# A change to a kernel

A Trainium2 kernel in Tile for eight cores. Each change is traced through the code before it is run; then its result is given, and at the end why.

## The reference

~~~python
import numpy as np
import jax
import jax.numpy as jnp
def _softmax(x, axis=-1):
    return jax.nn.softmax(x, axis=axis)
def _gelu(x):
    return jax.nn.gelu(x, approximate=True)
def _silu(x):
    return jax.nn.silu(x)
def _sigmoid(x):
    return jax.nn.sigmoid(x)
def _layernorm(x, axis=-1, eps=1e-05):
    m = jnp.mean(x, axis=axis, keepdims=True)
    v = jnp.var(x, axis=axis, keepdims=True)
    return (x - m) / jnp.sqrt(v + eps)
def _scatter_add(tgt, idx, src, axis=0):
    return tgt.at[idx].add(src)
def _segment_sum(src, seg, n):
    return jax.ops.segment_sum(src, seg, n)
kernel_name = 'mk_adj_ffn_d1_adj_r2_e3c1ee'
def setup_float32(seed: int=0):
    np.random.seed(seed)
    _w = jnp.asarray
    def _rec_inputs():
        import jax
        import jax.numpy as jnp
        _gk = jax.random.key(0)
        x = -0.0002928 + 1 * jax.random.normal(jax.random.fold_in(_gk, 1), (16, 512, 128), jnp.float32)
        _w = (1.0 + jnp.arange(512, dtype=jnp.float32)) ** (-0.5)
        _w = _w / _w.mean()
        _pij = jnp.clip(0.00390625 * _w[:, None] * _w[None, :], 0.0, 1.0)
        _a = jax.random.uniform(jax.random.fold_in(_gk, 2), (16, 512, 512)) < _pij
        _af = _a.astype(jnp.float32)
        _af = _af * jax.random.uniform(jax.random.fold_in(_gk, 3), (16, 512, 512), jnp.float32, 0.05, 0.999995)
        adj = _af
        return (x, adj)
    x, adj = _rec_inputs()
    def _L0_gnn_setup():
        import jax, jax.numpy as jnp
        import numpy as np
        B, N, D = (4, 2048, 128)
        DENSITY = 0.02
        key = jax.random.key(0)
        kx, ka1, ka2, kwt, kbt, kwh, kth = jax.random.split(key, 7)
        x = jax.random.normal(kx, (B, N, D), dtype=jnp.float32)
        mask = jax.random.uniform(ka1, (B, N, N)) < DENSITY
        vals = jax.random.uniform(ka2, (B, N, N), dtype=jnp.float32)
        adj = jnp.where(mask, vals, 0.0).astype(jnp.float32)
        s = 0.02
        W_t = s * jax.random.normal(kwt, (D, D), dtype=jnp.float32)
        b_t = s * jax.random.normal(kbt, (D,), dtype=jnp.float32)
        W_h = s * jax.random.normal(kwh, (D, D), dtype=jnp.float32)
        theta = s * jax.random.normal(kth, (D, D), dtype=jnp.float32)
        return {'x': x, 'adj': adj, 'W_t': W_t, 'b_t': b_t, 'W_h': W_h, 'theta': theta}
    _L0_gnn_all = _L0_gnn_setup()
    _L0_gnn_in = {k: v for k, v in _L0_gnn_all.items() if k in ('W_t', 'b_t', 'W_h', 'theta')}
    del _L0_gnn_all
    def _L0_ffn_setup():
        import jax, jax.numpy as jnp
        import numpy as np
        B, S, D, F, E, K = (8, 1024, 128, 512, 8, 2)
        key = jax.random.key(0)
        ks = jax.random.split(key, 10)
        s = 0.02
        return {'x': jax.random.normal(ks[0], (B, S, D), dtype=jnp.float32), 'Wr': jax.random.normal(ks[1], (D, E), dtype=jnp.float32) * s, 'W1s': jax.random.normal(ks[2], (D, F), dtype=jnp.float32) * s, 'b1s': jnp.zeros((F,), dtype=jnp.float32), 'W2s': jax.random.normal(ks[3], (F, D), dtype=jnp.float32) * s, 'b2s': jnp.zeros((D,), dtype=jnp.float32), 'W1p': jax.random.normal(ks[4], (E, D, F), dtype=jnp.float32) * s, 'b1p': jnp.zeros((E, F), dtype=jnp.float32), 'W2p': jax.random.normal(ks[5], (E, F, D), dtype=jnp.float32) * s, 'b2p': jnp.zeros((E, D), dtype=jnp.float32)}
    _L0_ffn_all = _L0_ffn_setup()
    _L0_ffn_in = {k: v for k, v in _L0_ffn_all.items() if k in ('Wr', 'W1s', 'b1s', 'W2s', 'b2s', 'W1p', 'b1p', 'W2p', 'b2p')}
    del _L0_ffn_all
    return {'x': x, 'adj': adj, 'L0_gnn_W_t': _L0_gnn_in['W_t'], 'L0_gnn_b_t': _L0_gnn_in['b_t'], 'L0_gnn_W_h': _L0_gnn_in['W_h'], 'L0_gnn_theta': _L0_gnn_in['theta'], 'L0_ffn_Wr': _L0_ffn_in['Wr'], 'L0_ffn_W1s': _L0_ffn_in['W1s'], 'L0_ffn_b1s': _L0_ffn_in['b1s'], 'L0_ffn_W2s': _L0_ffn_in['W2s'], 'L0_ffn_b2s': _L0_ffn_in['b2s'], 'L0_ffn_W1p': _L0_ffn_in['W1p'], 'L0_ffn_b1p': _L0_ffn_in['b1p'], 'L0_ffn_W2p': _L0_ffn_in['W2p'], 'L0_ffn_b2p': _L0_ffn_in['b2p']}
def reference_float32(x, adj, L0_gnn_W_t, L0_gnn_b_t, L0_gnn_W_h, L0_gnn_theta, L0_ffn_Wr, L0_ffn_W1s, L0_ffn_b1s, L0_ffn_W2s, L0_ffn_b2s, L0_ffn_W1p, L0_ffn_b1p, L0_ffn_W2p, L0_ffn_b2p):
    import jax
    import jax.numpy as jnp
    def _L0_gnn_ref(x, adj, W_t, b_t, W_h, theta):
        import jax, jax.numpy as jnp
        import numpy as np
        B, N, D = (4, 2048, 128)
        DENSITY = 0.02
        in_degrees = jnp.sum(adj, axis=-1)
        norm = jnp.power(in_degrees + 1e-06, -0.5)[..., None]
        f_hom = jnp.einsum('bnd,de->bne', x, theta) * norm
        f_hom = jnp.einsum('bnm,bmd->bnd', adj, f_hom) * norm
        f_het = jnp.einsum('bnd,de->bne', x, W_h)
        gate = jax.nn.sigmoid(jnp.einsum('bnd,de->bne', x, W_t) + b_t)
        out = gate * f_hom + (1.0 - gate) * f_het
        return jax.nn.elu(out)
    def _L0_ffn_ref(x, Wr, W1s, b1s, W2s, b2s, W1p, b1p, W2p, b2p):
        import jax, jax.numpy as jnp
        import numpy as np
        B, S, D, F, E, K = (8, 1024, 128, 512, 8, 2)
        gelu = lambda t: jax.nn.gelu(t, approximate=False)
        shared = gelu(x @ W1s + b1s) @ W2s + b2s
        rw = jax.nn.softmax(x @ Wr, axis=-1)
        topw, topi = jax.lax.top_k(rw, K)
        topw = topw / jnp.sum(topw, axis=-1, keepdims=True)
        mask = jnp.sum(jax.nn.one_hot(topi, E, dtype=topw.dtype) * topw[..., None], axis=-2)
        h = gelu(jnp.einsum('bsd,edf->bsef', x, W1p) + b1p)
        priv = jnp.einsum('bsef,efd->bsed', h, W2p) + b2p
        routed = jnp.einsum('bsed,bse->bsd', priv, mask)
        return shared + routed
    x = x + _L0_gnn_ref(_layernorm(x, axis=-1), adj, L0_gnn_W_t, L0_gnn_b_t, L0_gnn_W_h, L0_gnn_theta)
    x = x + _L0_ffn_ref(_layernorm(x, axis=-1), L0_ffn_Wr, L0_ffn_W1s, L0_ffn_b1s, L0_ffn_W2s, L0_ffn_b2s, L0_ffn_W1p, L0_ffn_b1p, L0_ffn_W2p, L0_ffn_b2p)
    return x
_drawn_inputs = setup_float32
def setup_float32(seed=0):
    import zlib
    import numpy as np
    out = dict(_drawn_inputs(seed))
    spreads = {'L0_ffn_b1s': (0.0, 0.8),
     'L0_ffn_b2s': (0.0, 0.8),
     'L0_ffn_b1p': (0.0, 0.8),
     'L0_ffn_b2p': (0.0, 2.0)}
    factors = {'L0_gnn_b_t': 5.716,
     'L0_gnn_W_h': 8.0,
     'L0_ffn_Wr': 8.0,
     'L0_ffn_W1s': 8.0,
     'L0_ffn_W2s': 8.0,
     'L0_ffn_W1p': 8.0,
     'L0_ffn_W2p': 8.0}
    for name, (base, spread) in spreads.items():
        noise = np.random.default_rng([zlib.crc32(name.encode()), seed]).standard_normal(out[name].shape)
        drawn = base * np.exp(spread * noise) if base else spread * noise
        out[name] = jnp.asarray(drawn.astype(out[name].dtype))
    for name, factor in factors.items():
        out[name] = (out[name] * factor).astype(out[name].dtype)
    return out
def setup_inputs():
    return {k: jnp.asarray(v).astype(jnp.bfloat16) for k, v in setup_float32(0).items()}
def reference(**inputs):
    out = reference_float32(**{k: v.astype(jnp.float32) for k, v in inputs.items()})
    return jax.tree.map(lambda v: v.astype(jnp.bfloat16), out)
~~~

## The kernel

This version passes the check below.

~~~python
from contextlib import ExitStack
import concourse.bass as bass
import concourse.tile as tile
from concourse import mybir
from concourse.masks import make_identity, make_upper_triangular
F32 = mybir.dt.float32
BF = mybir.dt.bfloat16
ACTF = mybir.ActivationFunctionType
OP = mybir.AluOpType
PE = mybir.EngineType.PE
C = 104
def input_shard_spec():
    ax = ("core_a", "core_b", "hbm")
    return {"x": (ax, None, None), "adj": (ax, None, None)}
def kernel(tc, ins, outs):
    nc = tc.nc
    out = outs[0]
    with ExitStack() as es:
        cst = es.enter_context(tc.tile_pool(name="cst", bufs=1))
        wrk = es.enter_context(tc.tile_pool(name="wrk", bufs=2))
        hp = es.enter_context(tc.tile_pool(name="hp", bufs=3))
        ps1 = es.enter_context(tc.psum_pool(name="ps1", bufs=4))
        ps2 = es.enter_context(tc.psum_pool(name="ps2", bufs=2))
        ones = cst.tile([128, 512], BF, name="ones")
        nc.vector.memset(ones[:], 1.0)
        ident = cst.tile([128, 128], BF, name="ident")
        make_identity(nc, ident[:])
        neghalf = cst.tile([128, 4], F32, name="neghalf")
        nc.vector.memset(neghalf[:], -0.5)
        eps = cst.tile([128, 2], F32, name="eps")
        nc.vector.memset(eps[:, 0:1], 1e-5)
        nc.vector.memset(eps[:, 1:2], 1e-6)
        upper = cst.tile([128, 128], BF, name="upper")
        make_upper_triangular(nc, upper[:], 1.0, diag=False)
        iota_i = cst.tile([128, C, 4], mybir.dt.int32, name="iota_i")
        nc.gpsimd.iota(iota_i[:], pattern=[[1, C], [0, 4]], base=0, channel_multiplier=0)
        iota = cst.tile([128, C, 4], BF, name="iota")
        nc.vector.tensor_copy(iota[:], iota_i[:])
        x_sb = cst.tile([128, 8, 128], BF, name="x_sb")
        adj_sb = cst.tile([128, 8, 512], BF, name="adj_sb")
        wg = cst.tile([128, 3, 128], BF, name="wg")
        bt = cst.tile([1, 128], BF, name="bt")
        wr = cst.tile([128, 8], BF, name="wr")
        wrl = cst.tile([128, 8], BF, name="wrl")
        wr2 = cst.tile([128, 16], BF, name="wr2")
        nc.gpsimd.memset(wr2[:], 0.0)
        b2 = cst.tile([128, 128], BF, name="b2")
        nc.gpsimd.memset(b2[:], 0.0)
        w1 = cst.tile([128, 9, 512], BF, name="w1")
        w1l = cst.tile([128, 9, 512], BF, name="w1l")
        w2 = cst.tile([128, 9, 4, 128], BF, name="w2")
        def load_x(b, eng):
            eng.dma_start(out=x_sb[:, b * 4:b * 4 + 4, :], in_=ins["x"][b].rearrange("(p i) d -> p i d", i=4))
        def load_adj(b, eng):
            eng.dma_start(out=adj_sb[:, b * 4:b * 4 + 4, :], in_=ins["adj"][b].rearrange("(p i) m -> p i m", i=4))
        load_x(0, nc.sync)
        load_x(1, nc.sync)
        load_adj(0, nc.sync)
        nc.scalar.dma_start(out=wg[:, 2, :], in_=ins["L0_gnn_theta"][:, :])
        load_adj(1, nc.sync)
        nc.scalar.dma_start(out=wg[:, 0, :], in_=ins["L0_gnn_W_t"][:, :])
        nc.scalar.dma_start(out=wg[:, 1, :], in_=ins["L0_gnn_W_h"][:, :])
        nc.scalar.dma_start(out=bt[:], in_=ins["L0_gnn_b_t"][:].rearrange("(o d) -> o d", o=1))
        nc.sync.dma_start(out=wr[:], in_=ins["L0_ffn_Wr"][:, :])
        nc.sync.dma_start(out=wrl[0:127, :], in_=ins["L0_ffn_Wr"][127:128, :].to_broadcast([127, 8]))
        nc.sync.dma_start(out=w1[0:127, 8, :], in_=ins["L0_ffn_W1s"][0:127, :])
        nc.sync.dma_start(out=w1l[0:127, 8, :], in_=ins["L0_ffn_W1s"][127:128, :].to_broadcast([127, 512]))
        nc.sync.dma_start(out=w1[127:128, 8, :], in_=ins["L0_ffn_b1s"][:].rearrange("(o f) -> o f", o=1))
        nc.sync.dma_start(out=w1[127:128, 0:8, :], in_=ins["L0_ffn_b1p"][:, :].rearrange("e (o f) -> o e f", o=1))
        for lo, hi in ((0, 2), (2, 8)):
            nc.sync.dma_start(out=w1[0:127, lo:hi, :], in_=ins["L0_ffn_W1p"][lo:hi, 0:127, :].rearrange("e d f -> d e f"))
            nc.sync.dma_start(out=w1l[0:127, lo:hi, :], in_=ins["L0_ffn_W1p"][lo:hi, 127:128, :].rearrange("e d f -> d e f").to_broadcast([127, hi - lo, 512]))
        nc.sync.dma_start(out=b2[0:8, :], in_=ins["L0_ffn_b2p"][:, :])
        nc.sync.dma_start(out=b2[8:9, :], in_=ins["L0_ffn_b2s"][:].rearrange("(o d) -> o d", o=1))
        nc.sync.dma_start(out=w2[:, 8, :, :], in_=ins["L0_ffn_W2s"][:, :].rearrange("(t p) d -> p t d", p=128))
        for lo, hi in ((0, 2), (2, 5), (5, 8)):
            nc.sync.dma_start(out=w2[:, lo:hi, :, :].rearrange("p e t d -> p (e t) d"), in_=ins["L0_ffn_W2p"][lo:hi].rearrange("e (t p) d -> p (e t) d", p=128))
        adjT = cst.tile([128, 2, 4, 512], BF, name="adjT")
        xn = cst.tile([128, 8, 128], BF, name="xn")
        xnT = cst.tile([128, 8, 128], BF, name="xnT")
        xn2 = cst.tile([128, 8, 128], BF, name="xn2")
        xn2T = cst.tile([128, 8, 128], BF, name="xn2T")
        x1 = cst.tile([128, 8, 128], F32, name="x1")
        nc.vector.memset(xn2[:, :, 127:128], 1.0)
        maskb = cst.tile([128, 8, 9], BF, name="maskb")
        nc.vector.memset(maskb[:], 1.0)
        maskT = cst.tile([128, 8, 128], BF, name="maskT")
        nc.gpsimd.memset(maskT[:], 0.0)
        iota_pi = cst.tile([128, 1], mybir.dt.int32, name="iota_pi")
        nc.gpsimd.iota(iota_pi[:], pattern=[[0, 1]], base=0, channel_multiplier=1)
        iota_p = cst.tile([128, 1], F32, name="iota_p")
        nc.vector.tensor_copy(iota_p[:], iota_pi[:])
        pmd = nc.dram_tensor("pmd", [4, 8, 256], BF)
        warm = ps2.tile([128, 512], F32, name="warm", tag="q")
        for _ in range(9):
            nc.tensor.matmul(warm[:], lhsT=ones[:, 0:128], rhs=ones[:], start=True, stop=True)
        rsd = cst.tile([128, 8], F32, name="rsd")
        nrm = cst.tile([128, 8], F32, name="nrm")
        hnrm = cst.tile([128, 8], F32, name="hnrm")
        st = cst.tile([128, 8, 6], F32, name="st")
        mv = cst.tile([128, 8, 2], F32, name="mv")
        vd = cst.tile([128, 8, 2], F32, name="vd")
        deg = cst.tile([128, 8], F32, name="deg")
        xm1 = cst.tile([128, 8, 128], F32, name="xm1")
        z = cst.tile([128, 8, 128], BF, name="z")
        tg = cst.tile([128, 8, 128], F32, name="tg")
        a2 = cst.tile([128, 8, 128], F32, name="a2")
        gh = cst.tile([128, 8, 128], F32, name="gh")
        oo = cst.tile([128, 8, 128], F32, name="oo")
        rl = cst.tile([128, 8, 128], F32, name="rl")
        hs = cst.tile([128, 4, 128], F32, name="hs")
        nm2 = cst.tile([128, 8], F32, name="nm2")
        ee = cst.tile([128, 8, 128], F32, name="ee")
        ppx = cst.tile([128, 8, 128], F32, name="ppx")
        st2 = cst.tile([128, 8, 6], F32, name="st2")
        mv2 = cst.tile([128, 8, 2], F32, name="mv2")
        ve2 = cst.tile([128, 8], F32, name="ve2")
        rs2 = cst.tile([128, 8], F32, name="rs2")
        V, S, G, T = nc.vector, nc.scalar, nc.gpsimd, nc.tensor
        hold = {}
        def stats(b):
            for t in range(b * 4, b * 4 + 4):
                V.bn_stats(out=st[:, t, :], in_=x_sb[:, t, :])
            for t in range(b * 4, b * 4 + 4):
                V.bn_aggr(out=mv[:, t, :], in_=st[:, t, :])
        def degrees(b):
            pd = ps1.tile([128, 4], F32, name="pd", tag="p")
            for i in range(4):
                for mt in range(4):
                    T.matmul(pd[:, i:i + 1], lhsT=adjT[:, b, mt, i * 128:(i + 1) * 128], rhs=ones[:, 0:1], start=(mt == 0), stop=(mt == 3))
            hold["pd", b] = pd
        def apply_v(t):
            V.tensor_scalar(out=xn[:, t, :], in0=x_sb[:, t, :], scalar1=mv[:, t, 0:1], scalar2=rsd[:, t:t + 1], op0=OP.subtract, op1=OP.mult)
        def apply_g(t):
            G.tensor_scalar(out=xn[:, t, :], in0=x_sb[:, t, :], scalar1=mv[:, t, 0:1], scalar2=rsd[:, t:t + 1], op0=OP.subtract, op1=OP.mult)
        def less1(b):
            for t in range(b * 4, b * 4 + 4):
                G.tensor_scalar(out=xm1[:, t, :], in0=x_sb[:, t, :], scalar1=1.0, scalar2=-1.0, op0=OP.mult, op1=OP.add)
        def adj_t(b, mt):
            pa = ps1.tile([128, 4, 128], BF, name="pa", tag="p")
            for i in range(4):
                T.transpose(pa[:, i, :], adj_sb[:, b * 4 + i, mt::4], ident[:])
            hold["pa", b, mt] = pa
        def adj_t1(mts):
            if "pa1" not in hold:
                pa1 = ps2.tile([128, 4, 4, 128], BF, name="pa1", tag="q")
                hold["pa1"] = pa1
            for mt in mts:
                for i in range(4):
                    T.transpose(hold["pa1"][:, mt, i, :], adj_sb[:, 4 + i, mt::4], ident[:])
        def adj_c1(lo, hi):
            S.copy(adjT[:, 1, lo:hi, :], hold["pa1"][:, lo:hi].rearrange("p m i n -> p m (i n)"))
        def adj_c(b, mt, eng):
            src = hold["pa", b, mt][:].rearrange("p i n -> p (i n)")
            if eng is S:
                S.copy(adjT[:, b, mt, :], src)
            else:
                V.tensor_copy(adjT[:, b, mt, :], src)
        def trans(src, dst, t0, nt, eng):
            pt = ps1.tile([128, nt, 128], BF, name="pt", tag="p")
            for i in range(nt):
                T.transpose(pt[:, i, :], src[:, t0 + i, :], ident[:])
            if eng is S:
                S.copy(dst[:, t0:t0 + nt, :], pt[:])
            else:
                V.tensor_copy(dst[:, t0:t0 + nt, :], pt[:])
        def hom(b):
            pz = ps1.tile([128, 4, 128], F32, name="pz", tag="p")
            for i in range(4):
                T.matmul(pz[:, i, :], lhsT=xnT[:, b * 4 + i, :], rhs=wg[:, 2, :], start=True, stop=True)
            hold["pz", b] = pz
        def zscale(b, eng):
            t0 = b * 4
            if eng is V:
                V.tensor_tensor(out=z[:, t0:t0 + 4, :], in0=hold["pz", b][:], in1=nrm[:, t0:t0 + 4].unsqueeze(2).to_broadcast([128, 4, 128]), op=OP.mult)
            else:
                for i in range(4):
                    S.mul(z[:, t0 + i, :], hold["pz", b][:, i, :], nrm[:, t0 + i:t0 + i + 1])
        def gates(b):
            pth = ps2.tile([128, 4, 256], F32, name="pth", tag="q")
            for i in range(4):
                T.matmul(pth[:, i, :], lhsT=xnT[:, b * 4 + i, :], rhs=wg[:, 0:2, :].rearrange("p k d -> p (k d)"), start=True, stop=False)
                T.matmul(pth[:, i, 0:128], lhsT=ones[0:1, 0:128], rhs=bt[:], start=False, stop=True)
            hold["pth", b] = pth
        def tanh_g(b):
            S.activation(tg[:, b * 4:b * 4 + 4, :], hold["pth", b][:, :, 0:128], ACTF.Tanh, scale=0.5)
        def het(b):
            V.scalar_tensor_tensor(out=a2[:, b * 4:b * 4 + 4, :], in0=tg[:, b * 4:b * 4 + 4, :], scalar=1.0, in1=hold["pth", b][:, :, 128:256], op0=OP.subtract, op1=OP.mult)
        def het_g(b):
            s = slice(b * 4, b * 4 + 4)
            S.copy(hs[:], hold["pth", b][:, :, 128:256])
            G.tensor_tensor(out=a2[:, s, :], in0=tg[:, s, :], in1=hs[:], op=OP.mult)
            G.tensor_tensor(out=a2[:, s, :], in0=a2[:, s, :], in1=hs[:], op=OP.subtract)
        def agg(b, h):
            ph = ps1.tile([128, 2, 128], F32, name="ph", tag="p")
            for i in range(2):
                n0 = (h * 2 + i) * 128
                for mt in range(4):
                    T.matmul(ph[:, i, :], lhsT=adjT[:, b, mt, n0:n0 + 128], rhs=z[:, b * 4 + mt, :], start=(mt == 0), stop=(mt == 3))
            hold["ph", b, h] = ph
        def half(b, h):
            return slice(b * 4 + h * 2, b * 4 + h * 2 + 2)
        def mix(b, h):
            s = half(b, h)
            V.scalar_tensor_tensor(out=gh[:, s, :], in0=tg[:, s, :], scalar=1.0, in1=hold["ph", b, h][:], op0=OP.add, op1=OP.mult)
        def osum(b, h):
            s = half(b, h)
            for t in range(s.start, s.stop):
                V.scalar_tensor_tensor(out=oo[:, t, :], in0=gh[:, t, :], scalar=hnrm[:, t:t + 1], in1=a2[:, t, :], op0=OP.mult, op1=OP.add)
        def neg(b, h):
            s = half(b, h)
            if b == 0:
                V.tensor_scalar(out=gh[:, s, :], in0=oo[:, s, :], scalar1=0.0, scalar2=-1.0, op0=OP.min, op1=OP.mult)
            else:
                S.activation(gh[:, s, :], oo[:, s, :], ACTF.Relu, scale=-1.0)
        def expo(b, h):
            s = half(b, h)
            S.activation(ee[:, s, :], gh[:, s, :], ACTF.Exp, scale=-1.0)
        def relux(b, h):
            s = half(b, h)
            S.activation(rl[:, s, :], oo[:, s, :], ACTF.Relu)
            G.tensor_tensor(out=ppx[:, s, :], in0=rl[:, s, :], in1=xm1[:, s, :], op=OP.add)
        def resid(b, h):
            s = half(b, h)
            V.tensor_tensor(out=x1[:, s, :], in0=ee[:, s, :], in1=ppx[:, s, :], op=OP.add)
        def stats2(b, h):
            s = half(b, h)
            for t in range(s.start, s.stop):
                V.bn_stats(out=st2[:, t, :], in_=x1[:, t, :])
            for t in range(s.start, s.stop):
                V.bn_aggr(out=mv2[:, t, :], in_=st2[:, t, :])
            V.tensor_scalar(out=ve2[:, s], in0=mv2[:, s, 1], scalar1=1e-5, scalar2=None, op0=OP.add)
            G.tensor_tensor(out=rs2[:, s], in0=ve2[:, s], in1=neghalf[:, 0:2], op=OP.pow)
        def apply2(b, h):
            t = half(b, h).start
            V.scalar_tensor_tensor(out=nm2[:, t:t + 1], in0=mv2[:, t, 0:1], scalar=-1.0, in1=rs2[:, t:t + 1], op0=OP.mult, op1=OP.mult)
            V.tensor_scalar(out=xn2[:, t + 1, 0:127], in0=x1[:, t + 1, 0:127], scalar1=mv2[:, t + 1, 0:1], scalar2=rs2[:, t + 1:t + 2], op0=OP.subtract, op1=OP.mult)
            S.activation(xn2[:, t, 0:127], x1[:, t, 0:127], ACTF.Identity, bias=nm2[:, t:t + 1], scale=rs2[:, t:t + 1])
        def trans2(b, h):
            trans(xn2, xn2T, b * 4 + h * 2, 2, V)
        def wsub(e):
            G.tensor_tensor(out=w1[0:127, e, :], in0=w1[0:127, e, :], in1=w1l[0:127, e, :], op=OP.subtract)
        wrf = cst.tile([128, 8], F32, name="wrf")
        def wrsub():
            G.tensor_tensor(out=wrf[0:127, :], in0=wr[0:127, :], in1=wrl[0:127, :], op=OP.subtract)
            G.tensor_copy(wr2[0:127, 0:8], wrf[0:127, :])
            G.tensor_tensor(out=wr2[0:127, 8:16], in0=wrf[0:127, :], in1=wr2[0:127, 0:8], op=OP.subtract)
        lgs = cst.tile([128, 8, 8], F32, name="lgs")
        selb = cst.tile([128, 8, 8], BF, name="selb")
        pm = cst.tile([128, 8, 8], BF, name="pm")
        st_ = [cst.tile([128, 16 * C + 96], BF, name=f"slot{k}") for k in range(2)]
        hhs = [cst.tile([128, 8 * C + 24], BF, name=f"hh{k}") for k in range(4)]
        for k in range(2):
            nc.gpsimd.memset(st_[k][:, 16 * C:], 0.0)
        for k in range(4):
            nc.gpsimd.memset(hhs[k][:, 8 * C:], 0.0)
        def slot_w(g, t, e):
            o = (t * 2 + e // 4) * C * 4 + e % 4
            return st_[g % 2][:, o:o + 509:4]
        xgs = [cst.tile([128, 8, C], BF, name=f"xg{k}") for k in range(2)]
        pts = [cst.tile([128, 8, 256], BF, name=f"pts{k}") for k in range(2)]
        pmts = [cst.tile([8, 256], BF, name=f"pmt{k}") for k in range(2)]
        pmb = [cst.tile([128, 8, 256], BF, name=f"pmb{k}") for k in range(2)]
        wsb = [cst.tile([C, 8], F32, name=f"wsb{k}") for k in range(2)]
        ys = [cst.tile([128, 8, 128], BF, name=f"ys{k}") for k in range(2)]
        for k in range(2):
            nc.gpsimd.memset(ys[k][:], 0.0)
        def route_a(g):
            pl = ps1.tile([128, 2, 16], F32, name="pl", tag="p")
            for i in range(2):
                T.matmul(pl[:, i, :], lhsT=xn2T[:, g * 2 + i, :], rhs=wr2[:], start=True, stop=True)
            lo = wrk.tile([128, 2, 8], F32, name="lo")
            V.tensor_copy(lo[:], pl[:, :, 8:16])
            V.tensor_tensor(out=lgs[:, g * 2:g * 2 + 2, :], in0=pl[:, :, 0:8], in1=lo[:], op=OP.add)
        def route_b(g):
            t0 = g * 2
            lg = lgs[:, t0:t0 + 2, :]
            top = wrk.tile([128, 2, 8], F32, name="top")
            for i in range(2):
                V.max(out=top[:, i, :], in_=lgs[:, t0 + i, :])
            V.tensor_tensor(out=selb[:, t0:t0 + 2, :], in0=lg, in1=top[:, :, 1:2].to_broadcast([128, 2, 8]), op=OP.is_ge)
            sm = wrk.tile([128, 2, 1], F32, name="sm")
            V.tensor_tensor(out=sm[:], in0=top[:, :, 0:1], in1=top[:, :, 1:2], op=OP.add)
            dl = wrk.tile([128, 2, 8], F32, name="dl")
            V.scalar_tensor_tensor(out=dl[:], in0=sm[:].to_broadcast([128, 2, 8]), scalar=-0.5, in1=lg, op0=OP.mult, op1=OP.add)
            td = wrk.tile([128, 2, 8], F32, name="td")
            S.activation(td[:], dl[:], ACTF.Tanh)
            pq = ps1.tile([128, 2, 8], F32, name="pq", tag="p")
            T.matmul(pq[:, 0, :], lhsT=upper[:], rhs=selb[:, t0, :], start=True, stop=True)
            T.matmul(pq[:, 1, :], lhsT=upper[:], rhs=selb[:, t0 + 1, :], start=True, stop=False)
            T.matmul(pq[:, 1, :], lhsT=ones[:, 0:128], rhs=selb[:, t0, :], start=False, stop=True)
            off = wrk.tile([128, 2, 8], F32, name="off")
            V.tensor_scalar(out=off[:], in0=selb[:, t0:t0 + 2, :], scalar1=-1000.0, scalar2=1000.0, op0=OP.mult, op1=OP.add)
            V.tensor_tensor(out=pm[:, t0:t0 + 2, :], in0=pq[:], in1=off[:], op=OP.add)
            hold["td", g] = td
        def route_c(g):
            t0 = g * 2
            wv = wrk.tile([128, 2, 8], F32, name="wv")
            V.tensor_scalar(out=wv[:], in0=hold["td", g][:], scalar1=0.5, scalar2=0.5, op0=OP.mult, op1=OP.add)
            V.tensor_tensor(out=maskb[:, t0:t0 + 2, 0:8], in0=wv[:], in1=selb[:, t0:t0 + 2, :], op=OP.mult)
        def sgen(g):
            V.tensor_tensor(out=st_[g % 2][:, 0:16 * C].rearrange("p (q c e) -> p q c e", q=4, e=4), in0=iota[:].unsqueeze(1).to_broadcast([128, 4, C, 4]), in1=pm[:, g * 2:g * 2 + 2, :].rearrange("p t (h e) -> p (t h) e", e=4).unsqueeze(2).to_broadcast([128, 4, C, 4]), op=OP.is_equal)
        def gather(g, hf):
            xg = ps1.tile([128, C, 4], F32, name="xg", tag="p")
            for t in range(2):
                T.matmul(xg[:].rearrange("p c e -> p (c e)"), lhsT=xn2[:, g * 2 + t, :], rhs=st_[g % 2][:, (t * 2 + hf) * 4 * C:(t * 2 + hf + 1) * 4 * C], start=(t == 0), stop=(t == 1))
            S.copy(xgs[g % 2][:, hf * 4:hf * 4 + 4, :], xg[:].rearrange("p c e -> p e c"))
        def spread(g):
            pp = ps1.tile([8, 2, 128], BF, name="pp", tag="p")
            for t in range(2):
                T.transpose(pp[:, t, :], pm[:, g * 2 + t, :], ident[:])
            V.tensor_copy(pmts[g % 2][:], pp[:].rearrange("e t n -> e (t n)"))
            nc.sync.dma_start(out=pmd[g], in_=pmts[g % 2][:])
            nc.sync.dma_start(out=pmb[g % 2][:].rearrange("p e n -> p (e n)"), in_=pmd[g:g + 1].rearrange("o e n -> o (e n)").to_broadcast([128, 2048]))
        def tpose(g, h):
            V.tensor_scalar(out=pts[g % 2][:, h * 4:h * 4 + 4, :], in0=pmb[g % 2][:, h * 4:h * 4 + 4, :], scalar1=iota_p[:, 0:1], scalar2=None, op0=OP.is_equal)
        def wsl(g):
            pw = ps1.tile([128, 8], F32, name="pw", tag="p")
            for e in range(8):
                for t in range(2):
                    T.matmul(pw[:, e:e + 1], lhsT=slot_w(g, t, e), rhs=maskb[:, g * 2 + t, e:e + 1], start=(t == 0), stop=(t == 1))
            V.tensor_copy(wsb[g % 2][:], pw[0:C, :])
            pmt = ps1.tile([9, 2, 128], BF, name="pmt", tag="p")
            for t in range(2):
                T.transpose(pmt[:, t, :], maskb[:, g * 2 + t, :], ident[:])
            V.tensor_copy(maskT[0:9, g * 2:g * 2 + 2, :], pmt[:])
        def em1(g, p):
            phh = ps2.tile([128, 2, 512], F32, name="phh", tag="q")
            for k in range(2):
                for ft in range(4):
                    T.matmul(phh[:, k, ft * C:(ft + 1) * C], lhsT=w1[:, 2 * p + k, ft * 128:(ft + 1) * 128], rhs=xgs[g % 2][:, 2 * p + k, :], start=True, stop=True)
            hh = hhs[(g * 4 + p) % 4]
            S.activation(hh[:, 0:8 * C].rearrange("p (k n) -> p k n", k=2), phh[:, :, 0:4 * C], ACTF.Gelu)
        def em2(g, p):
            hh = hhs[(g * 4 + p) % 4]
            py = ps1.tile([128, 2, 128], F32, name="py", tag="p")
            for k in range(2):
                for ft in range(4):
                    T.matmul(py[:, k, :], lhsT=hh[:, (k * 4 + ft) * C:(k * 4 + ft) * C + 128], rhs=w2[:, 2 * p + k, ft, :], start=(ft == 0), stop=(ft == 3))
            V.tensor_tensor(out=ys[g % 2][0:C, 2 * p:2 * p + 2, :], in0=py[0:C], in1=wsb[g % 2][:, 2 * p:2 * p + 2].unsqueeze(2).to_broadcast([C, 2, 128]), op=OP.mult)
        def scat(g):
            po = ps1.tile([128, 2, 128], F32, name="po", tag="p")
            for t in range(2):
                T.matmul(po[:, t, :], lhsT=maskT[:, g * 2 + t, :], rhs=b2[:], start=True, stop=False)
                for e in range(8):
                    T.matmul(po[:, t, :], lhsT=pts[g % 2][:, e, t * 128:(t + 1) * 128], rhs=ys[g % 2][:, e, :], start=False, stop=(e == 7))
            V.tensor_tensor(out=fin[g][:], in0=po[:], in1=acc[:, g * 2:g * 2 + 2, :], op=OP.add)
        acc = x1
        fin = [cst.tile([128, 2, 128], BF, name=f"fin{g}") for g in range(4)]
        every = [cst.tile([128, 8, 256], BF, name=f"every{g}") for g in range(4)]
        def shm1(b, fp):
            if fp == 0:
                hold["hsh", b] = hp.tile([128, 4, 512], BF, name="hsh")
            phh = ps2.tile([128, 2, 512], F32, name="phh", tag="q")
            for k in range(2):
                ft = fp * 2 + k
                T.matmul(phh[:, k, :], lhsT=w1[:, 8, ft * 128:(ft + 1) * 128], rhs=xn2T[:, b * 4:b * 4 + 4, :].rearrange("p i n -> p (i n)"), start=True, stop=True)
            S.activation(hold["hsh", b][:, fp * 2:fp * 2 + 2, :], phh[:], ACTF.Gelu)
        def shm2(b, h):
            hsh = hold["hsh", b]
            py = ps1.tile([128, 2, 128], F32, name="pys", tag="p")
            for i in range(2):
                n0 = (h * 2 + i) * 128
                for ft in range(4):
                    T.matmul(py[:, i, :], lhsT=hsh[:, ft, n0:n0 + 128], rhs=w2[:, 8, ft, :], start=(ft == 0), stop=(ft == 3))
            s = half(b, h)
            V.tensor_tensor(out=acc[:, s, :], in0=py[:], in1=acc[:, s, :], op=OP.add)
        def ship(gs):
            with tc.collective(replica_groups=[list(range(8))], shared_outs=[every[g][:] for g in gs], sems=len(gs)) as cc:
                incs = []
                for g, recv in zip(gs, cc.sems):
                    incs.append(cc.remote_dma_broadcast_einops(every[g][:], fin[g][:].rearrange("p t d -> p (t d)"), remote_sem=recv, repeat="R p f -> S p R f"))
                for g, recv, inc in zip(gs, cc.sems, incs):
                    cc.wait_inc(recv, inc, acquire=[every[g][:]])
            for g in gs:
                b, g0 = g // 2, g % 2
                nc.sync.dma_start(out=out[:, :, :].rearrange("(r b) (p i) d -> b p r (i d)", i=4, b=2)[b, :, :, g0 * 256:g0 * 256 + 256], in_=every[g][:])
        es.enter_context(tc.manual_schedule(engines={PE, mybir.EngineType.Activation, mybir.EngineType.DVE, mybir.EngineType.Pool}))
        stats(0)
        stats(1)
        S.activation(vd[:, :, 0], mv[:, :, 1], ACTF.Sqrt, bias=eps[:, 0:1])
        for mt in range(4):
            adj_t(0, mt)
        for mt in range(3):
            adj_c(0, mt, S)
        S.mul(wg[:, 1, :], wg[:, 1, :], -0.5)
        V.reciprocal(out=rsd[:], in_=vd[:, :, 0])
        for t in range(4):
            apply_v(t)
        for t in range(4, 8):
            apply_g(t)
        less1(0)
        less1(1)
        wrsub()
        wsub(8)
        wsub(0)
        adj_c(0, 3, V)
        trans(xn, xnT, 0, 4, V)
        adj_t1([0])
        degrees(0)
        hom(0)
        gates(0)
        adj_t1([1, 2, 3])
        S.activation(vd[:, 0:4, 1], hold["pd", 0][:], ACTF.Sqrt, bias=eps[:, 1:2])
        V.reciprocal(out=nrm[:, 0:4], in_=vd[:, 0:4, 1])
        V.tensor_scalar(out=hnrm[:, 0:4], in0=nrm[:, 0:4], scalar1=0.5, scalar2=None, op0=OP.mult)
        zscale(0, V)
        tanh_g(0)
        agg(0, 0)
        agg(0, 1)
        het(0)
        trans(xn, xnT, 4, 4, V)
        adj_c1(0, 2)
        adj_c1(2, 4)
        mix(0, 0)
        osum(0, 0)
        neg(0, 0)
        mix(0, 1)
        osum(0, 1)
        neg(0, 1)
        hom(1)
        degrees(1)
        gates(1)
        S.activation(vd[:, 4:8, 1], hold["pd", 1][:], ACTF.Identity, bias=eps[:, 1:2])
        G.tensor_tensor(out=nrm[:, 4:8], in0=vd[:, 4:8, 1], in1=neghalf[:], op=OP.pow)
        expo(0, 0)
        relux(0, 0)
        G.tensor_scalar(out=hnrm[:, 4:8], in0=nrm[:, 4:8], scalar1=0.5, scalar2=0.0, op0=OP.mult, op1=OP.add)
        tanh_g(1)
        expo(0, 1)
        relux(0, 1)
        zscale(1, S)
        agg(1, 0)
        agg(1, 1)
        resid(0, 0)
        stats2(0, 0)
        het(1)
        resid(0, 1)
        stats2(0, 1)
        wsub(1)
        mix(1, 0)
        osum(1, 0)
        apply2(0, 0)
        trans2(0, 0)
        route_a(0)
        mix(1, 1)
        osum(1, 1)
        neg(1, 0)
        expo(1, 0)
        relux(1, 0)
        apply2(0, 1)
        trans2(0, 1)
        neg(1, 1)
        expo(1, 1)
        relux(1, 1)
        wsub(2)
        wsub(3)
        route_b(0)
        shm1(0, 0)
        sgen(0)
        spread(0)
        route_a(1)
        shm1(0, 1)
        wsub(4)
        wsub(5)
        gather(0, 0)
        gather(0, 1)
        em1(0, 0)
        route_c(0)
        route_b(1)
        wsl(0)
        shm2(0, 0)
        em1(0, 1)
        em2(0, 0)
        resid(1, 0)
        stats2(1, 0)
        wsub(6)
        wsub(7)
        tpose(0, 0)
        em1(0, 2)
        em2(0, 1)
        sgen(1)
        spread(1)
        tpose(0, 1)
        em1(0, 3)
        em2(0, 2)
        resid(1, 1)
        stats2(1, 1)
        gather(1, 0)
        gather(1, 1)
        em2(0, 3)
        route_c(1)
        wsl(1)
        em1(1, 0)
        apply2(1, 0)
        shm2(0, 1)
        em1(1, 1)
        scat(0)
        em2(1, 0)
        tpose(1, 0)
        apply2(1, 1)
        em1(1, 2)
        em2(1, 1)
        trans2(1, 0)
        tpose(1, 1)
        route_a(2)
        em1(1, 3)
        em2(1, 2)
        trans2(1, 1)
        route_b(2)
        shm1(1, 0)
        em2(1, 3)
        sgen(2)
        spread(2)
        route_a(3)
        shm1(1, 1)
        gather(2, 0)
        gather(2, 1)
        route_c(2)
        shm2(1, 0)
        route_b(3)
        em1(2, 0)
        shm2(1, 1)
        wsl(2)
        em1(2, 1)
        scat(1)
        em2(2, 0)
        sgen(3)
        spread(3)
        tpose(2, 0)
        ship([0, 1])
        em1(2, 2)
        em2(2, 1)
        tpose(2, 1)
        route_c(3)
        em1(2, 3)
        em2(2, 2)
        gather(3, 0)
        gather(3, 1)
        wsl(3)
        em1(3, 0)
        em2(2, 3)
        tpose(3, 0)
        em1(3, 1)
        scat(2)
        em2(3, 0)
        tpose(3, 1)
        em1(3, 2)
        em2(3, 1)
        em1(3, 3)
        em2(3, 2)
        em2(3, 3)
        scat(3)
        ship([2, 3])
~~~

## The check

Each version is built for the chip and then run in the instruction-level simulator with its race detector on. The run must end, and the outputs must be finite and agree with the reference within bounds. A version can fail by a data race, a semaphore race, a deadlock, NaN or inf, wrong values, a read of memory that it has not written, or a refusal by the build. The simulator fills memory that was never written with NaN and refuses most reads of bytes that still belong to an earlier tile. Tile gives a tile its slot at its first write; tiles of one tag take their slots in the order in which the code first writes them, while other ready work may be reordered; a deadlock over slots is found when the kernel is built.

## Change 1, to the kernel above

~~~diff
--- before.py
+++ after.py
@@ -191,6 +191,11 @@
             S.copy(hs[:], hold["pth", b][:, :, 128:256])
             G.tensor_tensor(out=a2[:, s, :], in0=tg[:, s, :], in1=hs[:], op=OP.mult)
             G.tensor_tensor(out=a2[:, s, :], in0=a2[:, s, :], in1=hs[:], op=OP.subtract)
+        def heat(n):
+            if "heat" not in hold:
+                hold["heat"] = ps2.tile([128, 512], F32, name="heat", tag="q")
+            for _ in range(n):
+                T.matmul(hold["heat"][:], lhsT=ones[:, 0:128], rhs=ones[:], start=True, stop=True)
         def agg(b, h):
             ph = ps1.tile([128, 2, 128], F32, name="ph", tag="p")
             for i in range(2):
@@ -300,11 +305,14 @@
             V.tensor_tensor(out=maskb[:, t0:t0 + 2, 0:8], in0=wv[:], in1=selb[:, t0:t0 + 2, :], op=OP.mult)
         def sgen(g):
             V.tensor_tensor(out=st_[g % 2][:, 0:16 * C].rearrange("p (q c e) -> p q c e", q=4, e=4), in0=iota[:].unsqueeze(1).to_broadcast([128, 4, C, 4]), in1=pm[:, g * 2:g * 2 + 2, :].rearrange("p t (h e) -> p (t h) e", e=4).unsqueeze(2).to_broadcast([128, 4, C, 4]), op=OP.is_equal)
-        def gather(g, hf):
+        def gather(g, hf, eng=None):
             xg = ps1.tile([128, C, 4], F32, name="xg", tag="p")
             for t in range(2):
                 T.matmul(xg[:].rearrange("p c e -> p (c e)"), lhsT=xn2[:, g * 2 + t, :], rhs=st_[g % 2][:, (t * 2 + hf) * 4 * C:(t * 2 + hf + 1) * 4 * C], start=(t == 0), stop=(t == 1))
-            S.copy(xgs[g % 2][:, hf * 4:hf * 4 + 4, :], xg[:].rearrange("p c e -> p e c"))
+            if eng is V:
+                V.tensor_copy(xgs[g % 2][:, hf * 4:hf * 4 + 4, :], xg[:].rearrange("p c e -> p e c"))
+            else:
+                S.copy(xgs[g % 2][:, hf * 4:hf * 4 + 4, :], xg[:].rearrange("p c e -> p e c"))
         def spread(g):
             pp = ps1.tile([8, 2, 128], BF, name="pp", tag="p")
             for t in range(2):
@@ -430,8 +438,10 @@
         expo(0, 1)
         relux(0, 1)
         zscale(1, S)
+        heat(4)
         agg(1, 0)
         agg(1, 1)
+        heat(4)
         resid(0, 0)
         stats2(0, 0)
         het(1)
@@ -443,6 +453,7 @@
         apply2(0, 0)
         trans2(0, 0)
         route_a(0)
+        heat(6)
         mix(1, 1)
         osum(1, 1)
         neg(1, 0)
@@ -461,89 +472,89 @@
         spread(0)
         route_a(1)
         shm1(0, 1)
+        gather(0, 0, V)
+        gather(0, 1)
+        route_c(0)
+        em1(0, 0)
+        resid(1, 0)
+        stats2(1, 0)
         wsub(4)
-        wsub(5)
-        gather(0, 0)
-        gather(0, 1)
-        em1(0, 0)
-        route_c(0)
         route_b(1)
         wsl(0)
+        resid(1, 1)
+        stats2(1, 1)
+        wsub(5)
+        wsub(6)
+        wsub(7)
         shm2(0, 0)
         em1(0, 1)
         em2(0, 0)
-        resid(1, 0)
-        stats2(1, 0)
-        wsub(6)
-        wsub(7)
-        tpose(0, 0)
+        sgen(1)
+        spread(1)
+        route_c(1)
+        shm2(0, 1)
         em1(0, 2)
         em2(0, 1)
-        sgen(1)
-        spread(1)
-        tpose(0, 1)
+        apply2(1, 0)
+        gather(1, 0)
+        gather(1, 1)
+        apply2(1, 1)
         em1(0, 3)
         em2(0, 2)
-        resid(1, 1)
-        stats2(1, 1)
-        gather(1, 0)
-        gather(1, 1)
+        trans2(1, 0)
+        wsl(1)
+        trans2(1, 1)
+        route_a(2)
+        tpose(0, 0)
+        tpose(0, 1)
+        em1(1, 0)
         em2(0, 3)
-        route_c(1)
-        wsl(1)
-        em1(1, 0)
-        apply2(1, 0)
-        shm2(0, 1)
+        route_b(2)
+        route_a(3)
         em1(1, 1)
         scat(0)
         em2(1, 0)
-        tpose(1, 0)
-        apply2(1, 1)
+        sgen(2)
+        spread(2)
+        route_c(2)
+        shm1(1, 0)
+        route_b(3)
         em1(1, 2)
         em2(1, 1)
-        trans2(1, 0)
-        tpose(1, 1)
-        route_a(2)
-        em1(1, 3)
-        em2(1, 2)
-        trans2(1, 1)
-        route_b(2)
-        shm1(1, 0)
-        em2(1, 3)
-        sgen(2)
-        spread(2)
-        route_a(3)
         shm1(1, 1)
         gather(2, 0)
         gather(2, 1)
-        route_c(2)
+        route_c(3)
+        em1(1, 3)
+        em2(1, 2)
+        wsl(2)
+        sgen(3)
+        spread(3)
+        tpose(1, 0)
+        tpose(1, 1)
+        em1(2, 0)
+        em2(1, 3)
         shm2(1, 0)
-        route_b(3)
-        em1(2, 0)
-        shm2(1, 1)
-        wsl(2)
         em1(2, 1)
         scat(1)
         em2(2, 0)
-        sgen(3)
-        spread(3)
-        tpose(2, 0)
-        ship([0, 1])
+        shm2(1, 1)
+        gather(3, 0)
         em1(2, 2)
         em2(2, 1)
+        gather(3, 1)
+        wsl(3)
+        tpose(2, 0)
         tpose(2, 1)
-        route_c(3)
+        ship([0, 1])
         em1(2, 3)
         em2(2, 2)
-        gather(3, 0)
-        gather(3, 1)
-        wsl(3)
         em1(3, 0)
         em2(2, 3)
-        tpose(3, 0)
         em1(3, 1)
         scat(2)
         em2(3, 0)
+        tpose(3, 0)
         tpose(3, 1)
         em1(3, 2)
         em2(3, 1)
~~~

### Trace

1. Hunks in order.
 - `heat(n)`: one `[128, 512]` F32 PSUM tile on tag `"q"` of `ps2`, written by matmuls of `ones`, never read.
 - `gather(g, hf, eng=None)`: with `V` the evacuation of `xg` to `xgs` runs on VectorE.
 - Three `heat` calls: before `agg(1, 0)`, after `agg(1, 1)`, after `route_a(0)`.
 - The tail is reordered from `shm1(0, 1)` to `scat(2)`: it touches `st_`, `xgs`, `pmts`, `pmb`, `pts`, `wsb`, `ys`, `hhs`, `x1`, `maskb`, `w1`, and tags `"p"` and `"q"`.

2. Heat: space and slot. 512 F32 are 2048 bytes, one bank, in a tag whose slots are already 4096 bytes (`phh` is 2*512*4), so PSUM does not grow. Tag `"q"` is first written in the order warm, `pa1`, `pth(0)`, `pth(1)`, heat, `phh`. Does heat have a slot? Two slots exist. At heat's first write `pth(1)` is live until `het(1)`; `pth(0)` had its last reader in `het(0)`, earlier in the code, and `pa1` in `adj_c1(2, 4)`. One slot is free. The last write to heat is `heat(6)`, before `shm1(0, 0)`, and `het(1)` is before that too. Both slots can be released before the next `phh`, so no cycle arises. Each matmul has `start=True`, and `ones` was set at the top.

3. `gather` on VectorE: `V.tensor_copy(xgs[...], xg[:].rearrange("p c e -> p e c"))` reads one PSUM F32 operand and writes bf16 into SBUF. The Trainium skill's PSUM page lets VectorE read PSUM at any dtype, and the narrow-write restriction concerns PSUM outputs, not SBUF ones. Both views are `[128, 4, 104]`. Legal.

4. Selection slots `st_[g % 2]`. `sgen(0)` is read by `gather(0, *)` and `wsl(0)`; `sgen(2)` comes after both. `sgen(1)` is read by `gather(1, *)` and `wsl(1)`; `sgen(3)` comes after `wsl(1)`. `gather(2, *)` and `wsl(2)` follow `sgen(2)`; `gather(3, *)` and `wsl(3)` follow `sgen(3)`. Each reader sees its own group.

5. `xgs[g % 2]`. `gather(2, 0)` overwrites slot 0 after `em1(0, 3)`; `gather(3, 0)` overwrites slot 1 after `em1(1, 3)`. `em1(3, 0)` is after `gather(3, 1)`. `em1(0, 0)` follows both gathers of group 0. Consistent.

6. `pmb[g % 2]`: does `tpose(g)` read the copy of its own group? `spread(g)` ends with the DMA `out=pmb[g % 2][:]...` from `pmd[g:g + 1]`; `tpose` reads `in0=pmb[g % 2][:, h * 4:h * 4 + 4, :]`.
 - Group 0: `spread(0)`, later `tpose(0, 0)` and `tpose(0, 1)` ahead of `em1(1, 0)`, then `spread(2)` after `em2(1, 0)`. Correct.
 - Group 1: `spread(1)` stands after `em2(0, 0)`. The old `tpose(1, 0)` after `em2(1, 0)` and `tpose(1, 1)` after `trans2(1, 0)` are removed. The new text reads `wsl(2)`, `sgen(3)`, `spread(3)`, `tpose(1, 0)`, `tpose(1, 1)`. 3 % 2 is 1 and 1 % 2 is 1, so `spread(3)` fills `pmb[1]` with `pmd[3]` before any read of group 1's positions.
 - Group 2: `spread(2)`, `tpose(2, 0)`, `tpose(2, 1)`; nothing writes `pmb[0]` between. Correct.
 - Group 3: `tpose(3, *)` reads `pmb[1]`, still group 3. Correct.

7. Could that be a race instead, or might `tpose(1)` still see group 1? Tile derives its dependencies from the order in which accesses are traced. The second DMA into `pmb[1]` is a write after the first one's write, and `tpose(1, h)` is a read after the later write, so it waits for `spread(3)`'s DMA. Both transfers are ordered, and every schedule gives `tpose(1)` group 3's bytes. `pmb` is a pair of fixed `cst` tiles, so no third copy exists.

8. The effect: `pts[1]` becomes the one-hot of `pm` for tokens of group 3, while `ys[1]` holds the expert outputs of group 1, gathered through `st_[1]` of `sgen(1)`. `scat(1)` runs `T.matmul(po[:, t, :], lhsT=pts[g % 2][:, e, ...], rhs=ys[g % 2][:, e, :], ...)`, so group 1's weighted outputs are scattered onto rows chosen by group 3's routing. `fin[1]` gets wrong routed terms for its 256 rows, and `ship([0, 1])` sends them. The positions in `pm` are finite, unmatched ones are only unequal, and `ys` is finite with its pad rows zeroed, so no NaN arises. `L0_ffn_W1p` and `L0_ffn_W2p` are scaled by 8, so the routed terms are not negligible beside the residual.

9. Remaining buffers, for an earlier failure.
 - `pts[0]`: `tpose(2)` is after `scat(0)`; `pts[1]`: `tpose(3)` is after `scat(1)`.
 - `wsb`: `wsl(2)` is after `em2(0, 3)`, `wsl(3)` after `em2(1, 3)`.
 - `ys`: `em2(2, 0)` is after `scat(0)`, `em2(3, 0)` after `scat(1)`.
 - `hhs[p]`: `em1(1, 3)` is after `em2(0, 3)`, `em1(2, 3)` after `em2(1, 3)`, `em1(3, 0)` after `em2(2, 0)`.
 - `w1`: `wsub(4)` through `wsub(7)` precede `em1(0, 2)`.
 - `x1`: `resid(1, *)` follows `expo(1, *)` and `relux(1, *)`; `apply2(1, *)` precedes `shm2(1, *)`, which changes `acc`. `scat(1)` follows `shm2(0, 1)`; `scat(2)` and `scat(3)` follow `shm2(1, *)`.
 - `maskb`: `route_c(g)` precedes `wsl(g)` for every g. `td` with two buffers: at most one group is outstanding between `route_b` and `route_c`.

10. Deadlock: in the new tail every `"p"` and `"q"` tile is written and evacuated inside one function, with its readers next in code order. Running in program order is therefore always possible, and four plus two slots suffice. Deferring `tpose(1)` adds only a wait on the DMAs of `spread(3)`, of which the first reads `pmts[1]`, copied earlier, and the second reads `pmd[3]`.

11. Weighing: one fault, certain on every schedule, is `spread(3)` ahead of `tpose(1, 0)` and `tpose(1, 1)` on the same `pmb[1]`. It is ordered, finite and initialised, so the forecast is that the run ends and the comparison with the reference rejects group 1's rows: wrong values.

Verdict before the run: it gives wrong values (chance of passing: 2 in 100).

### Result

The version gave wrong values.

~~~text
AssertionError: relative error 1.207809e-01 > 2e-2
assert 0.12078087246571538 < 0.02
~~~

## Trying a fix

Trace steps 6 to 8 found it: `spread(3)` refills `pmb[1]` before `tpose(1, 0)` and `tpose(1, 1)` read it, so `scat(1)` pairs group 3's positions with group 1's `ys[1]`. That wrong routed part is the relative error 1.207809e-01 against 2e-2.

~~~diff
--- before.py
+++ after.py
@@ -530,7 +530,7 @@
         wsl(2)
         sgen(3)
-        spread(3)
         tpose(1, 0)
         tpose(1, 1)
+        spread(3)
         em1(2, 0)
         em2(1, 3)
~~~

Both `tpose(1, h)` calls now read `pmb[1]` while it holds `pmd[1]`, and the DMA of `spread(3)` waits for those reads. `tpose(3, h)` still follows `spread(3)`, and `pts[1]` is still filled before `scat(1)`. No tile or byte is added, and `pp` is evacuated inside `spread`, so no slot cycle arises. A recount of the other paired buffers finds no second stale read; a small risk remains in what the comparison hid. Chance of passing: 95 in 100.

The patched version passed the check.

The run confirms that reading `pmb[1]` before `spread(3)` refills it cures the fault; the patched version was not run on a chip. The rest of the change stays. Only `spread(3)`'s DMA into `pmb[1]` had to come after the two `tpose` calls; its copy into `pmts[1]` now also queues behind them on VectorE. The two calls could instead stand anywhere between `spread(1)` and `sgen(3)`, such as after `sgen(2)`.

## Why change 1 failed

A value in a reused buffer must be read before the next write to that buffer. The rule comes from the code: `spread(g)` and `tpose(g, h)` both index `pmb[g % 2]`, and dependencies follow code order. Before the change, `tpose(1, 1)` stood well before `spread(3)`.

A chip would be harmed too: the accesses are fully ordered, so it would compute the same wrong rows (not run).

The trace in hindsight. The forecast was right. Step 6 decided it, finding that "`spread(3)` fills `pmb[1]` with `pmd[3]` before any read of group 1's positions"; step 7 excluded a race and step 8 followed the rows to finite errors. Step 1 ends the reordered stretch at `scat(2)`, although `tpose(3, 0)` also moved past it to after `em2(3, 0)`. The failing result bears out step 8's judgement that the routed terms are not negligible. The patched version keeps `heat`, the VectorE `gather` and the rest of the new order, and its pass fits steps 2, 3, 9 and 10, which found no second fault there.

To carry over. When a reordering moves consumers of a double-buffered tile indexed `g % 2`, list its writes and reads in code order and check that every read of group g stands before the write of group g + 2. Ordered accesses alone do not make the value right.
